# A change to a kernel

A Trainium2 kernel in Tile for eight cores. Each change is traced through the code before it is run; then its result is given, and at the end why.

## The reference

~~~python
import numpy as np
import jax
import jax.numpy as jnp
def _softmax(x, axis=-1):
    return jax.nn.softmax(x, axis=axis)
def _gelu(x):
    return jax.nn.gelu(x, approximate=True)
def _silu(x):
    return jax.nn.silu(x)
def _sigmoid(x):
    return jax.nn.sigmoid(x)
def _layernorm(x, axis=-1, eps=1e-05):
    m = jnp.mean(x, axis=axis, keepdims=True)
    v = jnp.var(x, axis=axis, keepdims=True)
    return (x - m) / jnp.sqrt(v + eps)
def _scatter_add(tgt, idx, src, axis=0):
    return tgt.at[idx].add(src)
def _segment_sum(src, seg, n):
    return jax.ops.segment_sum(src, seg, n)
kernel_name = 'mk_xattn_ffn_d1_seqx_r4_3297f5'
def setup_float32(seed: int=0):
    np.random.seed(seed)
    _w = jnp.asarray
    def _rec_inputs():
        import jax
        import jax.numpy as jnp
        _rk = jax.random.key(0)
        x = 7.22e-05 + 1 * jax.random.normal(jax.random.fold_in(_rk, 1), (32, 256, 256), jnp.float32)
        _lenS = 256 - jax.random.randint(jax.random.fold_in(_rk, 7), (32,), 0, max(1, 256 // 4) + 1, jnp.int32)
        _lenS2 = 77 - jax.random.randint(jax.random.fold_in(_rk, 8), (32,), 0, max(1, 77 // 4) + 1, jnp.int32)
        _ctx_1024P = jax.random.normal(jax.random.fold_in(_rk, 11), (32, 16, 256), jnp.float32)
        _ctx_1024c = jax.random.dirichlet(jax.random.fold_in(_rk, 511), 0.3 * jnp.ones((16,), jnp.float32), (32, 77))
        _ctx_1024t = jnp.einsum('bsk,bkd->bsd', _ctx_1024c, _ctx_1024P)
        _ctx_1024t = _ctx_1024t * jax.lax.rsqrt(jnp.mean(jnp.square(_ctx_1024t)) + 1e-12) * 0.953939
        ctx_1024 = 4.13588e-05 + 0.999923 * (_ctx_1024t + 0.3 * jax.random.normal(jax.random.fold_in(_rk, 611), (32, 77, 256), jnp.float32))
        return (x, ctx_1024)
    x, ctx_1024 = _rec_inputs()
    def _L0_xattn_setup():
        import jax, jax.numpy as jnp
        import numpy as np
        B, T, D, H = (4, 512, 256, 8)
        HD = D // H
        def _heads(t):
            b, t_, _ = t.shape
            return t.reshape(b, t_, H, HD).transpose(0, 2, 1, 3)
        key = jax.random.key(0)
        ks = jax.random.split(key, 10)
        s = 1.0 / np.sqrt(D)
        return {'x': jax.random.normal(ks[0], (B, T, D), jnp.float32), 'y': jax.random.normal(ks[1], (B, T, D), jnp.float32), 'Wq': jax.random.normal(ks[2], (D, D), jnp.float32) * s, 'bq': jnp.zeros((D,), jnp.float32), 'Wk': jax.random.normal(ks[3], (D, D), jnp.float32) * s, 'bk': jnp.zeros((D,), jnp.float32), 'Wv': jax.random.normal(ks[4], (D, D), jnp.float32) * s, 'bv': jnp.zeros((D,), jnp.float32), 'Wo': jax.random.normal(ks[5], (D, D), jnp.float32) * s, 'bo': jnp.zeros((D,), jnp.float32)}
    _L0_xattn_all = _L0_xattn_setup()
    _L0_xattn_in = {k: v for k, v in _L0_xattn_all.items() if k in ('Wq', 'bq', 'Wk', 'bk', 'Wv', 'bv', 'Wo', 'bo')}
    del _L0_xattn_all
    def _L0_ffn_setup():
        import jax, jax.numpy as jnp
        import numpy as np
        D_IN, D_HID = (256, 1024)
        def _ternary(key, shape):
            return jax.random.randint(key, shape, -1, 2).astype(jnp.float32)
        def _tlin(x, w, s):
            return jnp.einsum('bsi,oi->bso', x, w) * s
        key = jax.random.key(0)
        ks = jax.random.split(key, 12)
        inv = lambda fan: 1.0 / np.sqrt(fan).astype(np.float32)
        return {'x': jax.random.normal(ks[0], (4, 512, D_IN), dtype=jnp.float32), 'w1_w': _ternary(ks[1], (D_HID, D_IN)), 'w1_s': jax.random.uniform(ks[2], (D_HID,), dtype=jnp.float32) * inv(D_IN), 'w2_w': _ternary(ks[3], (D_HID, D_IN)), 'w2_s': jax.random.uniform(ks[4], (D_HID,), dtype=jnp.float32) * inv(D_IN), 'h1_w': _ternary(ks[5], (D_HID, D_HID)), 'h1_s': jax.random.uniform(ks[6], (D_HID,), dtype=jnp.float32) * inv(D_HID), 'h2_w': _ternary(ks[7], (D_HID, D_HID)), 'h2_s': jax.random.uniform(ks[8], (D_HID,), dtype=jnp.float32) * inv(D_HID), 'w3_w': _ternary(ks[9], (D_IN, D_HID)), 'w3_s': jax.random.uniform(ks[10], (D_IN,), dtype=jnp.float32) * inv(D_HID)}
    _L0_ffn_all = _L0_ffn_setup()
    _L0_ffn_in = {k: v for k, v in _L0_ffn_all.items() if k in ('w1_w', 'w1_s', 'w2_w', 'w2_s', 'h1_w', 'h1_s', 'h2_w', 'h2_s', 'w3_w', 'w3_s')}
    del _L0_ffn_all
    return {'x': x, 'ctx_1024': ctx_1024, 'L0_xattn_Wq': _L0_xattn_in['Wq'], 'L0_xattn_bq': _L0_xattn_in['bq'], 'L0_xattn_Wk': _L0_xattn_in['Wk'], 'L0_xattn_bk': _L0_xattn_in['bk'], 'L0_xattn_Wv': _L0_xattn_in['Wv'], 'L0_xattn_bv': _L0_xattn_in['bv'], 'L0_xattn_Wo': _L0_xattn_in['Wo'], 'L0_xattn_bo': _L0_xattn_in['bo'], 'L0_ffn_w1_w': _L0_ffn_in['w1_w'], 'L0_ffn_w1_s': _L0_ffn_in['w1_s'], 'L0_ffn_w2_w': _L0_ffn_in['w2_w'], 'L0_ffn_w2_s': _L0_ffn_in['w2_s'], 'L0_ffn_h1_w': _L0_ffn_in['h1_w'], 'L0_ffn_h1_s': _L0_ffn_in['h1_s'], 'L0_ffn_h2_w': _L0_ffn_in['h2_w'], 'L0_ffn_h2_s': _L0_ffn_in['h2_s'], 'L0_ffn_w3_w': _L0_ffn_in['w3_w'], 'L0_ffn_w3_s': _L0_ffn_in['w3_s']}
def reference_float32(x, ctx_1024, L0_xattn_Wq, L0_xattn_bq, L0_xattn_Wk, L0_xattn_bk, L0_xattn_Wv, L0_xattn_bv, L0_xattn_Wo, L0_xattn_bo, L0_ffn_w1_w, L0_ffn_w1_s, L0_ffn_w2_w, L0_ffn_w2_s, L0_ffn_h1_w, L0_ffn_h1_s, L0_ffn_h2_w, L0_ffn_h2_s, L0_ffn_w3_w, L0_ffn_w3_s):
    import jax
    import jax.numpy as jnp
    def _L0_xattn_ref(x, y, Wq, bq, Wk, bk, Wv, bv, Wo, bo):
        import jax, jax.numpy as jnp
        import numpy as np
        B, T, D, H = (4, 512, 256, 8)
        HD = D // H
        def _heads(t):
            b, t_, _ = t.shape
            return t.reshape(b, t_, H, HD).transpose(0, 2, 1, 3)
        Tq, Tk = (x.shape[1], y.shape[1])
        q = _heads(x @ Wq.T + bq)
        k = _heads(y @ Wk.T + bk)
        v = _heads(y @ Wv.T + bv)
        scale = 1.0 / np.sqrt(HD)
        logits = jnp.einsum('bhqd,bhkd->bhqk', q, k) * scale
        causal = jnp.triu(jnp.full((Tq, Tk), -jnp.inf, jnp.float32), k=1)
        logits = logits + causal
        attn = jax.nn.softmax(logits, axis=-1)
        ctx = jnp.einsum('bhqk,bhkd->bhqd', attn, v)
        ctx = ctx.transpose(0, 2, 1, 3).reshape(x.shape[0], Tq, D)
        out = ctx @ Wo.T + bo
        return out
    def _L0_ffn_ref(x, w1_w, w1_s, w2_w, w2_s, h1_w, h1_s, h2_w, h2_s, w3_w, w3_s):
        import jax, jax.numpy as jnp
        import numpy as np
        D_IN, D_HID = (256, 1024)
        def _ternary(key, shape):
            return jax.random.randint(key, shape, -1, 2).astype(jnp.float32)
        def _tlin(x, w, s):
            return jnp.einsum('bsi,oi->bso', x, w) * s
        h = jax.nn.silu(_tlin(x, w1_w, w1_s)) * _tlin(x, w2_w, w2_s)
        h = jax.nn.gelu(_tlin(h, h1_w, h1_s), approximate=False)
        h = jax.nn.gelu(_tlin(h, h2_w, h2_s), approximate=False)
        return _tlin(h, w3_w, w3_s)
    x = x + _L0_xattn_ref(_layernorm(x, axis=-1), ctx_1024, L0_xattn_Wq, L0_xattn_bq, L0_xattn_Wk, L0_xattn_bk, L0_xattn_Wv, L0_xattn_bv, L0_xattn_Wo, L0_xattn_bo)
    x = x + _L0_ffn_ref(_layernorm(x, axis=-1), L0_ffn_w1_w, L0_ffn_w1_s, L0_ffn_w2_w, L0_ffn_w2_s, L0_ffn_h1_w, L0_ffn_h1_s, L0_ffn_h2_w, L0_ffn_h2_s, L0_ffn_w3_w, L0_ffn_w3_s)
    return x
_drawn_inputs = setup_float32
def setup_float32(seed=0):
    import zlib
    import numpy as np
    out = dict(_drawn_inputs(seed))
    spreads = {'L0_xattn_bq': (0.0, 0.1),
     'L0_xattn_bk': (0.0, 0.1),
     'L0_xattn_bv': (0.0, 0.1),
     'L0_xattn_bo': (0.0, 0.1)}
    factors = {}
    for name, (base, spread) in spreads.items():
        noise = np.random.default_rng([zlib.crc32(name.encode()), seed]).standard_normal(out[name].shape)
        drawn = base * np.exp(spread * noise) if base else spread * noise
        out[name] = jnp.asarray(drawn.astype(out[name].dtype))
    for name, factor in factors.items():
        out[name] = (out[name] * factor).astype(out[name].dtype)
    return out
def setup_inputs():
    return {k: jnp.asarray(v).astype(jnp.bfloat16) for k, v in setup_float32(0).items()}
def reference(**inputs):
    out = reference_float32(**{k: v.astype(jnp.float32) for k, v in inputs.items()})
    return jax.tree.map(lambda v: v.astype(jnp.bfloat16), out)
~~~

## The kernel

This version passes the check below. Lines that stand in the diff are not repeated here, as marked.

~~~python
from concourse import mybir
import concourse.bass as bass
AF = mybir.ActivationFunctionType
# ... lines 4 to 15 stand in the diff
def input_shard_spec():
    return {
        "x": (ALL, None, None),
        "ctx_1024": (ALL, None, None),
        "L0_ffn_w1_w": (ALL, None),
        "L0_ffn_w1_s": (ALL,),
        "L0_ffn_w2_w": (ALL, None),
        "L0_ffn_w2_s": (ALL,),
        "L0_ffn_h1_w": (ALL, None),
        "L0_ffn_h1_s": (ALL,),
        "L0_ffn_h2_w": (ALL, None),
# ... lines 27 to 265 stand in the diff
                    nc.tensor.transpose(ps[:, k], ws[:, o + k * P:o + (k + 1) * P], ident[:])
                mt = cp.tile([P, nblk, P], BF, name=f"mine{pi}")
                (nc.vector.tensor_copy if pi % 2 else nc.scalar.copy)(out=mt[:], in_=ps[:])
                inc = coll.remote_dma_broadcast_einops(dst[:], mt[:], remote_sem=coll.sems[pi], repeat="R p k f -> S p R k f")
                mine.append((pi, inc, dst))
            ps = psf.tile([P, 256], BF, name="pw3", tag="f")
            for t in range(2):
                nc.tensor.transpose(ps[:, t * P:(t + 1) * P], w3s[:, t], ident[:])
            mt = cp.tile([P, 256], BF, name="mine3")
            nc.vector.tensor_copy(out=mt[:], in_=ps[:])
            inc = coll.remote_dma_broadcast_einops(w3a[:], mt[:], remote_sem=coll.sems[3], repeat="R p f -> S p R f")
# ... lines 277 to 287 stand in the diff
~~~

## The check

Each version is built for the chip and then run in the instruction-level simulator with its race detector on. The run must end, and the outputs must be finite and agree with the reference within bounds. A version can fail by a data race, a semaphore race, a deadlock, NaN or inf, wrong values, a read of memory that it has not written, or a refusal by the build. The simulator fills memory that was never written with NaN and refuses most reads of bytes that still belong to an earlier tile. Tile gives a tile its slot at its first write; tiles of one tag take their slots in the order in which the code first writes them, while other ready work may be reordered; a deadlock over slots is found when the kernel is built. The race detector takes semaphore waits and drains, with what follows from them, as order. Queue order serves between TensorE's matmuls and transposes, except in the row-tile case below; on another engine it does not order a compute instruction's write after an earlier compute instruction's read, whatever the distance. It also counts as data races, when nothing orders them, two engines on one PSUM bank and 32-partition quadrant, reads included; two matmuls from different row tiles of one tiling mode into one bank and quadrant; and two Pool instructions in which different Q7 cores both read or both write the same 16 partitions, the cores being counted from each operand's start partition. A wait on an engine's compute instruction covers its earlier compute instructions. Most reads of SBUF or PSUM bytes last written under another tensor's name are refused, padding included.

## Change 1, to the kernel above

~~~diff
--- before.py
+++ after.py
@@ -4,12 +4,16 @@
 ALU = mybir.AluOpType
 BF = mybir.dt.bfloat16
 F32 = mybir.dt.float32
+I32 = mybir.dt.int32
 AX = mybir.AxisListType
 ALL = ("core_a", "core_b", "hbm")
 P = 128
 NB = 4
 TK = 77
+KM = 64
+KR = TK - KM
 H = 8
+NR = H * KR
 NEG = -1.0e30
 EPS = 1e-5
 SCALE = 32.0 ** -0.5
@@ -27,239 +31,344 @@
         "L0_ffn_h2_s": (ALL,),
         "L0_ffn_w3_w": (None, ALL),
     }
+def _merge(main, side, ratio):
+    acc = 0.0
+    for _ in main:
+        acc += ratio
+        while acc >= 1.0 and side is not None:
+            acc -= 1.0
+            if next(side, "end") == "end":
+                side = None
+    if side is not None:
+        for _ in side:
+            pass
 def kernel(tc, ins, outs):
     nc = tc.nc
     out = outs[0]
     x_in = ins["x"]
     ctx_in = ins["ctx_1024"]
+    NT = 2 * NB
     with (
         tc.sbuf_pool(name="const", bufs=1) as cp,
         tc.sbuf_pool(name="work", bufs=2) as wp,
         tc.psum_pool(name="psf", bufs=4) as psf,
-        tc.psum_pool(name="pss", bufs=1) as pss,
+        tc.psum_pool(name="pss", bufs=2) as pss,
         tc.psum_pool(name="pst", bufs=2) as pst,
     ):
+        nc.scalar.preload_act_table_set("natural_log_exp_and_others")
         xs = cp.tile([P, NB, 2, 256], BF, name="xs")
         cx = cp.tile([TK, NB, 256], BF, name="cx")
-        wn = {}
-        nc.sync.dma_start(out=xs[:, 0], in_=x_in[0].rearrange("(t p) d -> p t d", p=P))
-        nc.scalar.dma_start(out=cx[:], in_=ctx_in.rearrange("b k d -> k b d"))
-        for i, n in enumerate(("Wq", "Wk", "Wv", "Wo")):
-            wn[n] = cp.tile([P, 2, 256], BF, name="n_" + n)
-            (nc.sync if i % 2 == 0 else nc.scalar).dma_start(
-                out=wn[n][:], in_=ins["L0_xattn_" + n].rearrange("(t p) d -> p t d", p=P))
-        bq = cp.tile([P, 2], BF, name="bq")
-        bk = cp.tile([P, 2], BF, name="bk")
-        nc.sync.dma_start(out=bq[:], in_=ins["L0_xattn_bq"].rearrange("(t p) -> p t", p=P))
-        nc.scalar.dma_start(out=bk[:], in_=ins["L0_xattn_bk"].rearrange("(t p) -> p t", p=P))
-        bv = cp.tile([TK, 256], BF, name="bv")
+        wn = {n: cp.tile([P, 2, 256], BF, name="n_" + n) for n in ("Wq", "Wk", "Wv", "Wo")}
+        bias = cp.tile([P, 3, 2], BF, name="bias")
         bo = cp.tile([P, 256], BF, name="bo")
-        nc.gpsimd.dma_start(out=bv[:], in_=ins["L0_xattn_bv"][:].partition_broadcast(TK))
-        nc.gpsimd.dma_start(out=bo[:], in_=ins["L0_xattn_bo"][:].partition_broadcast(P))
+        sc = cp.tile([P, 6], BF, name="sc")
         wnat = cp.tile([P, 2560], BF, name="wnat")
         w3nat = cp.tile([P, 2, P], BF, name="w3nat")
-        sc = cp.tile([P, 6], BF, name="sc")
         offs = {"w1": (0, 256), "w2": (256, 256), "h1": (512, 1024), "h2": (1536, 1024)}
+        def ldx(e, b):
+            e.dma_start(out=xs[:, b], in_=x_in[b].rearrange("(t p) d -> p t d", p=P))
+        def ldw(e, n):
+            e.dma_start(out=wn[n][:], in_=ins["L0_xattn_" + n].rearrange("(t p) d -> p t d", p=P))
+        def ldf(e, n):
+            o, w = offs[n]
+            e.dma_start(out=wnat[:, o:o + w], in_=ins[f"L0_ffn_{n}_w"][:])
+        ldx(nc.sync, 0)
+        ldw(nc.scalar, "Wk")
+        nc.sync.dma_start(out=cx[:], in_=ctx_in.rearrange("b k d -> k b d"))
+        ldw(nc.scalar, "Wq")
+        for i, n in enumerate(("bk", "bq", "bv")):
+            nc.gpsimd.dma_start(out=bias[:, i], in_=ins["L0_xattn_" + n].rearrange("(t p) -> p t", p=P))
+        ldw(nc.sync, "Wv")
+        ldw(nc.scalar, "Wo")
+        ldf(nc.sync, "w1")
+        ldf(nc.scalar, "w2")
         for i, n in enumerate(("w1", "w2", "h1", "h2")):
-            o, w = offs[n]
-            e = nc.sync if i % 2 == 0 else nc.scalar
-            e.dma_start(out=wnat[:, o:o + w], in_=ins[f"L0_ffn_{n}_w"][:])
-            e.dma_start(out=sc[:, i:i + 1], in_=ins[f"L0_ffn_{n}_s"].rearrange("(p o) -> p o", o=1))
+            (nc.sync if i % 2 == 0 else nc.scalar).dma_start(
+                out=sc[:, i:i + 1], in_=ins[f"L0_ffn_{n}_s"].rearrange("(p o) -> p o", o=1))
+        nc.sync.dma_start(out=bo[:], in_=ins["L0_xattn_bo"][:].partition_broadcast(P))
+        ldf(nc.sync, "h1")
+        ldf(nc.scalar, "h2")
         nc.sync.dma_start(out=w3nat[:], in_=ins["L0_ffn_w3_w"].rearrange("(t p) i -> p t i", p=P))
         nc.scalar.dma_start(out=sc[:, 4:6], in_=ins["L0_ffn_w3_s"].rearrange("(t p) -> p t", p=P))
         for b in range(1, NB):
-            nc.sync.dma_start(out=xs[:, b], in_=x_in[b].rearrange("(t p) d -> p t d", p=P))
-        ident = cp.tile([P, P], BF, name="ident")
-        nc.gpsimd.memset(ident[:], 1.0)
-        nc.gpsimd.affine_select(out=ident[:], in_=ident[:], pattern=[[-1, P]], compare_op=ALU.is_equal,
-                                fill=0.0, base=0, channel_multiplier=1)
-        mask = cp.tile([P, TK], F32, name="mask")
-        nc.gpsimd.memset(mask[:], 0.0)
-        nc.gpsimd.affine_select(out=mask[:], in_=mask[:], pattern=[[-1, TK]], compare_op=ALU.is_ge,
-                                fill=NEG, base=0, channel_multiplier=1)
-        kblk = cp.tile([P, 2, NB, 4, TK], BF, name="kblk")
-        nc.gpsimd.memset(kblk[:], 0.0)
-        vext = cp.tile([TK, NB, H, 33], BF, name="vext")
-        nc.gpsimd.memset(vext[:, :, :, 32:33], 1.0)
-        scf = cp.tile([P, 6], F32, name="scf")
-        bqf = cp.tile([P, 2], F32, name="bqf")
-        bkf = cp.tile([P, 2], F32, name="bkf")
-        nc.vector.tensor_copy(out=bqf[:], in_=bq[:])
-        nc.vector.tensor_copy(out=bkf[:], in_=bk[:])
-        nc.vector.tensor_copy(out=scf[:], in_=sc[:])
+            ldx(nc.sync, b)
         w12a = cp.tile([P, 8, 4, P], BF, name="w12a")
         h1a = cp.tile([P, 8, 8, P], BF, name="h1a")
         h2a = cp.tile([P, 8, 8, P], BF, name="h2a")
         w3a = cp.tile([P, 8, 256], BF, name="w3a")
-        oall = cp.tile([P, 8, NB, 2, 256], BF, name="oall")
-        I32 = mybir.dt.int32
-        def layernorm(dst, src, n=2):
-            st = wp.tile([P, n, 6], F32, name="st", bufs=4)
-            mv = wp.tile([P, n, 2], F32, name="mv", bufs=4)
-            for t in range(n):
-                nc.vector.bn_stats(out=st[:, t], in_=src[:, t])
+        oall = cp.tile([P, NT, 8, 256], BF, name="oall")
+        groups = [list(range(8))]
+        TG = [(0,), (1,), (2, 3), (4, 5), (6,), (7,)]
+        coll_cm = tc.collective(replica_groups=groups, shared_outs=[w12a[:], h1a[:], h2a[:], w3a[:], oall[:]],
+                                sems=4 + len(TG))
+        coll = coll_cm.__enter__()
+        ident = cp.tile([P, P], BF, name="ident")
+        nc.vector.memset(ident[:], 1.0)
+        nc.gpsimd.affine_select(out=ident[:], in_=ident[:], pattern=[[-1, P]], compare_op=ALU.is_equal,
+                                fill=0.0, base=0, channel_multiplier=1)
+        kblk = cp.tile([P, 2, NB, 4, TK], BF, name="kblk")
+        nc.vector.memset(kblk[:], 0.0)
+        mask = cp.tile([P, TK], F32, name="mask")
+        nc.vector.memset(mask[:], 0.0)
+        nc.gpsimd.affine_select(out=mask[:], in_=mask[:], pattern=[[-1, TK]], compare_op=ALU.is_ge,
+                                fill=NEG, base=0, channel_multiplier=1)
+        vm = cp.tile([P, NB, 4, 2, 33], BF, name="vm")
+        nc.gpsimd.memset(vm[:], 0.0)
+        nc.gpsimd.memset(vm[0:KM, :, :, 0, 32:33], 1.0)
+        nc.gpsimd.memset(vm[KM:P, :, :, 1, 32:33], 1.0)
+        bm = cp.tile([NR, H, 33], BF, name="bm")
+        nc.gpsimd.memset(bm[:], 1.0)
+        nc.gpsimd.affine_select(out=bm[:], in_=bm[:], pattern=[[-KR, H], [0, 33]], compare_op=ALU.is_ge,
+                                fill=0.0, base=0, channel_multiplier=1)
+        nc.gpsimd.affine_select(out=bm[:], in_=bm[:], pattern=[[KR, H], [0, 33]], compare_op=ALU.is_ge,
+                                fill=0.0, base=KR - 1, channel_multiplier=-1)
+        vr = cp.tile([NR, NB, H, 33], BF, name="vr")
+        for b in range(NB):
+            nc.gpsimd.tensor_copy(out=vr[:, b], in_=bm[:])
+        epst = cp.tile([P, 1], F32, name="epst")
+        nc.vector.memset(epst[:], EPS)
+        biasf = cp.tile([P, 3, 2], F32, name="biasf")
+        nc.vector.tensor_copy(out=biasf[:], in_=bias[:])
+        def ln_stats(srcs, act):
+            n = len(srcs)
+            st = wp.tile([P, 2, 6], F32, name="st", bufs=4)
+            mv = wp.tile([P, 2, 2], F32, name="mv", bufs=4)
+            for t, s_ in enumerate(srcs):
+                nc.vector.bn_stats(out=st[:, t], in_=s_)
                 nc.vector.bn_aggr(out=mv[:, t], in_=st[:, t])
-            v = wp.tile([P, n], F32, name="v", bufs=4)
-            s = wp.tile([P, n], I32, name="s", bufs=4)
-            y = wp.tile([P, n], I32, name="y", bufs=4)
-            a = wp.tile([P, n], F32, name="a", bufs=4)
-            yf = y[:].bitcast(F32)
-            nc.vector.tensor_scalar(out=v[:], in0=mv[:, :, 1], scalar1=EPS, scalar2=None, op0=ALU.add)
-            nc.vector.tensor_scalar(out=s[:], in0=v[:].bitcast(I32), scalar1=1, scalar2=None,
-                                    op0=ALU.logical_shift_right)
-            nc.vector.tensor_scalar(out=y[:], in0=s[:], scalar1=-1.0, scalar2=1597463007.0,
-                                    op0=ALU.mult, op1=ALU.add)
-            for _ in range(3):
-                nc.vector.scalar_tensor_tensor(out=a[:], in0=yf, scalar=-0.5, in1=yf, op0=ALU.mult, op1=ALU.mult)
-                nc.vector.tensor_tensor(out=a[:], in0=a[:], in1=v[:], op=ALU.mult)
-                nc.vector.scalar_tensor_tensor(out=yf, in0=a[:], scalar=1.5, in1=yf, op0=ALU.add, op1=ALU.mult)
-            for t in range(n):
-                nc.vector.tensor_scalar(out=dst[:, t], in0=src[:, t], scalar1=mv[:, t, 0:1], scalar2=yf[:, t:t + 1],
-                                        op0=ALU.subtract, op1=ALU.mult)
-        def transpose_in(dst, src):
-            ps = pst.tile([P, 2, 256], BF, name="pT", tag="t")
-            for t in range(2):
-                for k in range(2):
-                    nc.tensor.transpose(ps[:, k, t * P:(t + 1) * P], src[:, t, k * P:(k + 1) * P], ident[:])
-            nc.vector.tensor_copy(out=dst, in_=ps[:])
-        wT = {}
-        for n in ("Wq", "Wk", "Wv", "Wo"):
-            wT[n] = cp.tile([P, 2, 256], BF, name="t_" + n)
-            ps = pst.tile([P, 2, 256], BF, name="pT", tag="t")
+            y = wp.tile([P, 2], I32, name="y", bufs=4)
+            yf = y[:, 0:n].bitcast(F32)
+            a = wp.tile([P, 2], F32, name="a", bufs=4)[:, 0:n]
+            if act:
+                nc.scalar.activation(out=a, in_=mv[:, 0:n, 1], func=AF.Ln, bias=epst[:])
+                nc.scalar.activation(out=yf, in_=a, func=AF.Exp, scale=-0.5)
+            else:
+                v = wp.tile([P, 2], F32, name="v", bufs=4)[:, 0:n]
+                s = wp.tile([P, 2], I32, name="s", bufs=4)[:, 0:n]
+                nc.vector.tensor_scalar(out=v, in0=mv[:, 0:n, 1], scalar1=EPS, scalar2=None, op0=ALU.add)
+                nc.vector.tensor_scalar(out=s, in0=v.bitcast(I32), scalar1=1, scalar2=None,
+                                        op0=ALU.logical_shift_right)
+                nc.vector.tensor_scalar(out=y[:, 0:n], in0=s, scalar1=-1.0, scalar2=1597463007.0,
+                                        op0=ALU.mult, op1=ALU.add)
+                for _ in range(3):
+                    nc.vector.scalar_tensor_tensor(out=a, in0=yf, scalar=-0.5, in1=yf, op0=ALU.mult, op1=ALU.mult)
+                    nc.vector.tensor_tensor(out=a, in0=a, in1=v, op=ALU.mult)
+                    nc.vector.scalar_tensor_tensor(out=yf, in0=a, scalar=1.5, in1=yf, op0=ALU.add, op1=ALU.mult)
+            return mv, yf
+        def ln_apply(dst, src, mv, yf, t):
+            nc.vector.tensor_scalar(out=dst, in0=src, scalar1=mv[:, t, 0:1], scalar2=yf[:, t:t + 1],
+                                    op0=ALU.subtract, op1=ALU.mult)
+        def transp2(dst, src, eng):
+            ps = pst.tile([P, 2, P], BF, name="pT", tag="t")
+            for k in range(2):
+                nc.tensor.transpose(ps[:, k], src[:, k * P:(k + 1) * P], ident[:])
+            if eng is nc.scalar:
+                nc.scalar.copy(out=dst, in_=ps[:])
+            else:
+                nc.vector.tensor_copy(out=dst, in_=ps[:])
+        wT = {n: cp.tile([P, 2, 256], BF, name="t_" + n) for n in wn}
+        def wtrans(n):
+            ps = psf.tile([P, 2, 256], BF, name="pWT", tag="f")
             for t in range(2):
                 for k in range(2):
                     nc.tensor.transpose(ps[:, k, t * P:(t + 1) * P], wn[n][:, t, k * P:(k + 1) * P], ident[:])
             nc.scalar.copy(out=wT[n][:], in_=ps[:])
         cT = cp.tile([P, 2, NB, TK], BF, name="cT")
-        pc = pst.tile([P, 2, NB, 80], BF, name="pc", tag="t")
-        for b in range(NB):
+        cTm = cp.tile([P, 2, NB, 2, KM], BF, name="cTm")
+        cTr = cp.tile([P, 2, NB, H, KR], BF, name="cTr")
+        def ctx_T(bs):
+            n = len(bs)
+            pc = psf.tile([P, 2, NB, 80], BF, name="pc", tag="f")
+            for i, b in enumerate(bs):
+                for k in range(2):
+                    nc.tensor.transpose(pc[:, k, i, 0:TK], cx[:, b, k * P:(k + 1) * P], ident[0:TK, 0:TK])
+            nc.vector.tensor_copy(out=cT[:, :, bs[0]:bs[0] + n], in_=pc[:, :, 0:n, 0:TK])
+            e = nc.vector if bs[0] == 0 else nc.gpsimd
+            for b in bs:
+                e.tensor_copy(out=cTm[:, :, b], in_=cT[:, :, b, 0:KM].unsqueeze(2).to_broadcast([P, 2, 2, KM]))
+                e.tensor_copy(out=cTr[:, :, b], in_=cT[:, :, b, KM:TK].unsqueeze(2).to_broadcast([P, 2, H, KR]))
+        def kproj(bs):
+            b0, n = bs[0], len(bs)
+            for m in range(2):
+                pk = psf.tile([P, NB, TK], F32, name="pk", tag="f")
+                for k in range(2):
+                    nc.tensor.matmul(pk[:, 0:n], wT["Wk"][:, k, m * P:(m + 1) * P], cT[:, k, b0:b0 + n],
+                                     start=k == 0, stop=k == 1)
+                for j in range(4):
+                    r = slice(32 * j, 32 * j + 32)
+                    if j % 2:
+                        nc.scalar.activation(out=kblk[r, m, b0:b0 + n, j, :], in_=pk[r, 0:n], func=AF.Identity,
+                                             bias=biasf[r, 0, m:m + 1])
+                    else:
+                        nc.vector.tensor_scalar(out=kblk[r, m, b0:b0 + n, j, :], in0=pk[r, 0:n],
+                                                scalar1=biasf[r, 0, m:m + 1], scalar2=None, op0=ALU.add)
+        def vproj(b):
+            pv = psf.tile([P, 2, 256], F32, name="pv", tag="f")
             for k in range(2):
-                nc.tensor.transpose(pc[:, k, b, 0:TK], cx[:, b, k * P:(k + 1) * P], ident[0:TK, 0:TK])
-        nc.vector.tensor_copy(out=cT[:], in_=pc[:, :, :, 0:TK])
-        for m in range(2):
-            pk = pst.tile([P, NB, TK], F32, name="pk", tag="t")
+                nc.tensor.matmul(pv[:, 0], cTm[:, k, b].rearrange("p i k -> p (i k)"),
+                                 wT["Wv"][:, k], start=k == 0, stop=k == 1)
             for k in range(2):
-                nc.tensor.matmul(pk[:], wT["Wk"][:, k, m * P:(m + 1) * P], cT[:, k],
+                nc.tensor.matmul(pv[0:NR, 1], cTr[:, k, b].rearrange("p h k -> p (h k)"),
+                                 wT["Wv"][:, k], start=k == 0, stop=k == 1)
+            pm = pv[:, 0].rearrange("p (c i d) -> p c i d", i=2, d=32)
+            nc.vector.tensor_copy(out=vm[0:KM, b, :, 0, 0:32], in_=pm[0:KM, :, 0])
+            nc.vector.tensor_copy(out=vm[KM:P, b, :, 1, 0:32], in_=pm[KM:P, :, 1])
+            nc.vector.tensor_tensor(out=vr[:, b, :, 0:32], in0=pv[0:NR, 1].rearrange("p (h d) -> p h d", d=32),
+                                    in1=bm[:, :, 0:32], op=ALU.mult)
+        cvec = cp.tile([P, 256], F32, name="cvec")
+        def cvec_proj():
+            ps = psf.tile([P, 256], F32, name="pcv", tag="f")
+            for k in range(2):
+                nc.tensor.matmul(ps[:], bias[:, 2, k:k + 1].to_broadcast([P, P]), wT["Wo"][:, k],
                                  start=k == 0, stop=k == 1)
-            for j in range(4):
-                nc.vector.tensor_scalar(
-                    out=kblk[32 * j:32 * j + 32, m, :, j, :], in0=pk[32 * j:32 * j + 32],
-                    scalar1=bkf[32 * j:32 * j + 32, m:m + 1], scalar2=None, op0=ALU.add)
-        for b in range(NB):
-            pv = pst.tile([TK, 256], F32, name="pv", tag="t")
-            for k in range(2):
-                nc.tensor.matmul(pv[:], cT[:, k, b], wT["Wv"][:, k], start=k == 0, stop=k == 1)
-            nc.vector.tensor_tensor(
-                out=vext[:, b, :, 0:32], in0=pv[:].rearrange("p (h d) -> p h d", d=32),
-                in1=bv[:].rearrange("p (h d) -> p h d", d=32), op=ALU.add)
+            nc.vector.tensor_tensor(out=cvec[:], in0=ps[:], in1=bo[:], op=ALU.add)
         x1s = {}
         xT1s = {}
-        def attention(b):
-            xb = wp.tile([P, 2, 256], F32, name="xb")
-            for t in range(2):
-                nc.gpsimd.tensor_tensor(out=xb[:, t], in0=xs[:, b, t], in1=bo[:], op=ALU.add)
-            xh = wp.tile([P, 2, 256], BF, name="xh")
-            layernorm(xh, xs[:, b])
-            xT = wp.tile([P, 2, 256], BF, name="xT")
-            transpose_in(xT[:], xh)
-            qT = wp.tile([P, 2, 256], BF, name="qT")
-            for m in range(2):
-                pq = pst.tile([P, 256], F32, name="pq", tag="t")
-                for k in range(2):
-                    nc.tensor.matmul(pq[:], wT["Wq"][:, k, m * P:(m + 1) * P], xT[:, k], start=k == 0, stop=k == 1)
-                nc.vector.tensor_scalar(out=qT[:, m], in0=pq[:], scalar1=bqf[:, m:m + 1], scalar2=None, op0=ALU.add)
-            x1 = wp.tile([P, 2, 256], F32, name="x1", bufs=3)
-            x1s[b] = x1
-            xh1 = wp.tile([P, 2, 256], BF, name="xh1")
-            for t in range(2):
-                S = pss.tile([P, 2, 512], F32, name="S")
+        def attention(ts, act):
+            b = ts[0] // 2
+            n = len(ts)
+            srcs = [xs[:, b, t % 2] for t in ts]
+            mv, yf = ln_stats(srcs, act)
+            xh = wp.tile([P, 2, 256], BF, name="xh", bufs=3)
+            for i in range(n):
+                ln_apply(xh[:, i], srcs[i], mv, yf, i)
+            yield
+            xT = [None] * n
+            qT = [None] * n
+            for i in range(n):
+                xT[i] = wp.tile([P, 2, P], BF, name="xT", bufs=4)
+                transp2(xT[i][:], xh[:, i], nc.vector)
+                yield
+            for i in range(n):
+                pq = pst.tile([P, 2, P], F32, name="pq", tag="t")
                 for m in range(2):
-                    nc.tensor.matmul(S[:, m, 0:4 * TK], qT[:, m, t * P:(t + 1) * P],
-                                     kblk[:, m, b].rearrange("p j k -> p (j k)"), start=True, stop=True)
-                Sv = S[:, :, 0:4 * TK].rearrange("p m (j k) -> p m j k", k=TK)
-                if t == 0:
-                    mb = mask[:].unsqueeze(1).unsqueeze(1).to_broadcast([P, 2, 4, TK])
-                    nc.vector.tensor_tensor(out=Sv, in0=Sv, in1=mb, op=ALU.add)
-                mx = wp.tile([P, 2, 4, 1], F32, name="mx")
-                nc.vector.tensor_reduce(out=mx[:].rearrange("p m j o -> p m (j o)"), in_=Sv, axis=AX.X, op=ALU.max)
-                Sm = wp.tile([P, 2, 4, TK], BF, name="Sm")
-                nc.vector.tensor_tensor(out=Sm[:], in0=Sv, in1=mx[:].to_broadcast([P, 2, 4, TK]), op=ALU.subtract)
-                Pm = wp.tile([P, H, TK], BF, name="Pm")
-                nc.scalar.activation(out=Pm[:].rearrange("p h k -> p (h k)"),
-                                     in_=Sm[:].rearrange("p m j k -> p (m j k)"), func=AF.Exp, scale=SCALE)
-                pP = pst.tile([TK, H, P], BF, name="pP", tag="t")
-                for h in range(H):
-                    nc.tensor.transpose(pP[:, h], Pm[:, h], ident[:])
-                PT = wp.tile([TK, H, P], BF, name="PT")
-                nc.scalar.copy(out=PT[:], in_=pP[:])
+                    for k in range(2):
+                        nc.tensor.matmul(pq[:, m], wT["Wq"][:, k, m * P:(m + 1) * P], xT[i][:, k],
+                                         start=k == 0, stop=k == 1)
+                qT[i] = wp.tile([P, 2, P], BF, name="qT", bufs=4)
+                nc.vector.tensor_tensor(out=qT[i][:], in0=pq[:], in1=biasf[:, 1].unsqueeze(2).to_broadcast([P, 2, P]),
+                                        op=ALU.add)
+                yield
+            Pm = [wp.tile([P, H, KM], BF, name="Pm", bufs=4) for i in range(n)]
+            Pr = [wp.tile([P, H, KR], BF, name="Pr", bufs=4) for i in range(n)]
+            for i in range(n):
+                Sm = wp.tile([P, H, TK], BF, name="Sm", bufs=3)
+                for m in range(2):
+                    S = pss.tile([P, 4, TK], F32, name="S")
+                    nc.tensor.matmul(S[:], qT[i][:, m], kblk[:, m, b], start=True, stop=True)
+                    if ts[i] % 2 == 0:
+                        nc.vector.tensor_tensor(out=S[:], in0=S[:], in1=mask[:].unsqueeze(1).to_broadcast([P, 4, TK]),
+                                                op=ALU.add)
+                    mx = wp.tile([P, 4, 1], F32, name="mx", bufs=4)
+                    nc.vector.tensor_reduce(out=mx[:, :, 0], in_=S[:], axis=AX.X, op=ALU.max)
+                    hs = slice(4 * m, 4 * m + 4)
+                    nc.vector.tensor_tensor(out=Sm[:, hs], in0=S[:], in1=mx[:].to_broadcast([P, 4, TK]), op=ALU.subtract)
+                    nc.scalar.activation(out=Pm[i][:, hs], in_=Sm[:, hs, 0:KM], func=AF.Exp, scale=SCALE)
+                    yield
+                nc.scalar.activation(out=Pr[i][:], in_=Sm[:, :, KM:TK], func=AF.Exp, scale=SCALE)
+            x1 = wp.tile([P, 2, 256], F32, name="x1", bufs=4)
+            for i in range(n):
+                xb = wp.tile([P, 256], F32, name="xb", bufs=4)
+                nc.gpsimd.tensor_tensor(out=xb[:], in0=srcs[i], in1=cvec[:], op=ALU.add)
+                pP = pst.tile([P, 5, P], BF, name="pP", tag="t")
+                for c in range(4):
+                    nc.tensor.transpose(pP[:, c], Pm[i][:, 2 * c:2 * c + 2].rearrange("p h k -> p (h k)"), ident[:])
+                nc.tensor.transpose(pP[0:NR, 4], Pr[i][:].rearrange("p h k -> p (h k)"), ident[:])
+                PT = wp.tile([P, 5, P], BF, name="PT", bufs=3)
+                nc.scalar.copy(out=PT[:, 0:4], in_=pP[:, 0:4])
+                nc.vector.tensor_copy(out=PT[0:NR, 4], in_=pP[0:NR, 4])
+                yield
                 pO = pst.tile([P, H, 33], F32, name="pO", tag="t")
-                for h in range(H):
-                    nc.tensor.matmul(pO[:, h], PT[:, h], vext[:, b, h], start=True, stop=True)
-                rz = wp.tile([P, H, 1], F32, name="rz")
+                nc.tensor.matmul(pO[:], PT[0:NR, 4], vr[:, b], start=True, stop=False, skip_group_check=True)
+                for c in range(4):
+                    nc.tensor.matmul(pO[:, 2 * c:2 * c + 2], PT[:, c], vm[:, b, c], start=False, stop=c == 3,
+                                     skip_group_check=True)
+                rz = wp.tile([P, H, 1], F32, name="rz", bufs=3)
                 nc.vector.reciprocal(out=rz[:], in_=pO[:, :, 32:33])
-                O = wp.tile([P, H, 32], BF, name="O")
+                O = wp.tile([P, H, 32], BF, name="O", bufs=3)
                 nc.vector.tensor_tensor(out=O[:], in0=pO[:, :, 0:32], in1=rz[:].to_broadcast([P, H, 32]), op=ALU.mult)
-                pOT = pst.tile([P, 2, P], BF, name="pOT", tag="t")
-                Of = O[:].rearrange("p h d -> p (h d)")
-                for k in range(2):
-                    nc.tensor.transpose(pOT[:, k], Of[:, k * P:(k + 1) * P], ident[:])
-                OT = wp.tile([P, 2, P], BF, name="OT")
-                nc.scalar.copy(out=OT[:], in_=pOT[:])
+                yield
+                OT = wp.tile([P, 2, P], BF, name="OT", bufs=3)
+                transp2(OT[:], O[:].rearrange("p h d -> p (h d)"), nc.scalar)
+                yield
                 py = pst.tile([P, 256], F32, name="py", tag="t")
                 for k in range(2):
                     nc.tensor.matmul(py[:], OT[:, k], wT["Wo"][:, k], start=k == 0, stop=k == 1)
-                nc.vector.tensor_tensor(out=x1[:, t], in0=py[:], in1=xb[:, t], op=ALU.add)
-            layernorm(xh1, x1)
-            xT1 = wp.tile([P, 2, 256], BF, name="xT1")
-            xT1s[b] = xT1
-            transpose_in(xT1[:], xh1)
-        def ffn(b, coll, recv):
-            xT1 = xT1s[b]
-            x1 = x1s[b]
-            hT = wp.tile([P, 8, 256], BF, name="hT")
-            for mp in range(4):
-                p1 = psf.tile([P, 2, 256], F32, name="p1", tag="f")
-                p2 = psf.tile([P, 2, 256], F32, name="p2", tag="f")
+                nc.vector.tensor_tensor(out=x1[:, i], in0=py[:], in1=xb[:], op=ALU.add)
+                yield
+            mv, yf = ln_stats([x1[:, i] for i in range(n)], act)
+            xh1 = wp.tile([P, 2, 256], BF, name="xh1", bufs=3)
+            xT1 = wp.tile([P, 2, n * P], BF, name=f"xT1_{n}", bufs=3)
+            for i in range(n):
+                ln_apply(xh1[:, i], x1[:, i], mv, yf, i)
+                transp2(xT1[:, :, i * P:(i + 1) * P], xh1[:, i], nc.vector)
+                yield
+            x1s[ts] = x1
+            xT1s[ts] = xT1
+        sem_i = [4]
+        def ffn(ts):
+            n = len(ts)
+            N = n * P
+            G = 4 // n
+            xT1 = xT1s[ts]
+            x1 = x1s[ts]
+            hT = wp.tile([P, 8, N], BF, name="hT", tag="hg", bufs=5)
+            for mp in range(8 // G):
+                p1 = psf.tile([P, G, N], F32, name="p1", tag="f")
+                p2 = psf.tile([P, G, N], F32, name="p2", tag="f")
                 for pp, w0 in ((p1, 0), (p2, 2)):
-                    for i in range(2):
+                    for i in range(G):
                         for k in range(2):
-                            nc.tensor.matmul(pp[:, i], w12a[:, 2 * mp + i, w0 + k], xT1[:, k], start=k == 0, stop=k == 1)
-                sl = wp.tile([P, 2, 256], BF, name="sl")
-                nc.scalar.activation(out=sl[:], in_=p1[:], func=AF.Silu)
-                nc.vector.tensor_tensor(out=hT[:, 2 * mp:2 * mp + 2], in0=sl[:], in1=p2[:], op=ALU.mult)
+                            nc.tensor.matmul(pp[:, i], w12a[:, G * mp + i, w0 + k], xT1[:, k], start=k == 0, stop=k == 1)
+                ms = slice(G * mp, G * mp + G)
+                th = wp.tile([P, G, N], BF, name="th", tag="th", bufs=3)
+                nc.scalar.activation(out=th[:], in_=p1[:], func=AF.Tanh, scale=0.5)
+                u = wp.tile([P, G, N], F32, name="u", tag="u", bufs=3)
+                nc.vector.scalar_tensor_tensor(out=u[:], in0=th[:], scalar=1.0, in1=p1[:], op0=ALU.add, op1=ALU.mult)
+                nc.vector.tensor_tensor(out=hT[:, ms], in0=u[:], in1=p2[:], op=ALU.mult)
+                yield
             cur = hT
             for nm, wa in (("g1", h1a), ("g2", h2a)):
-                g = wp.tile([P, 8, 256], BF, name=nm)
-                for mp in range(4):
-                    p1 = psf.tile([P, 2, 256], F32, name="p1", tag="f")
-                    for i in range(2):
+                g = wp.tile([P, 8, N], BF, name="g", tag="hg", bufs=5)
+                for mp in range(8 // G):
+                    p1 = psf.tile([P, G, N], F32, name="p1", tag="f")
+                    for i in range(G):
                         for k in range(8):
-                            nc.tensor.matmul(p1[:, i], wa[:, 2 * mp + i, k], cur[:, k], start=k == 0, stop=k == 7)
-                    nc.scalar.activation(out=g[:, 2 * mp:2 * mp + 2], in_=p1[:], func=AF.Gelu)
+                            nc.tensor.matmul(p1[:, i], wa[:, G * mp + i, k], cur[:, k], start=k == 0, stop=k == 7)
+                        if i % G == G // 2 - 1:
+                            yield
+                    nc.scalar.activation(out=g[:, G * mp:G * mp + G], in_=p1[:], func=AF.Gelu)
+                    yield
                 cur = g
-            ob = wp.tile([P, 2, 256], BF, name="ob")
+            ob = wp.tile([P, n, 256], BF, name=f"ob{n}")
             p3 = psf.tile([P, 2, 256], F32, name="p3", tag="f")
-            for t in range(2):
+            for t in range(n):
                 for k in range(8):
                     nc.tensor.matmul(p3[:, t], cur[:, k, t * P:(t + 1) * P], w3a[:, k], start=k == 0, stop=k == 7)
-            nc.vector.tensor_tensor(out=ob[:], in0=p3[:], in1=x1[:], op=ALU.add)
-            inc = coll.remote_dma_broadcast_einops(oall[:, :, b], ob[:], remote_sem=recv, repeat="R p t f -> S p R t f")
-            coll.wait_inc(recv, inc, acquire=[oall[:, :, b]])
-            ov = out.rearrange("(r b) (t p) d -> b t p r d", b=NB, p=P)
-            for t in range(2):
-                (nc.sync if t == 0 else nc.scalar).dma_start(out=ov[b, t], in_=oall[:, :, b, t])
-        groups = [list(range(8))]
-        with tc.collective(replica_groups=groups, shared_outs=[w12a[:], h1a[:], h2a[:], w3a[:], oall[:]], sems=8) as coll:
-            ws = cp.tile([P, 2560], BF, name="ws")
+                yield
+            nc.vector.tensor_tensor(out=ob[:], in0=p3[:, 0:n], in1=x1[:, 0:n], op=ALU.add)
+            recv = coll.sems[sem_i[0]]
+            sem_i[0] += 1
+            dst = oall[:, ts[0]:ts[0] + n]
+            inc = coll.remote_dma_broadcast_einops(dst, ob[:], remote_sem=recv, repeat="R p t f -> S p t R f")
+            coll.wait_inc(recv, inc, acquire=[dst])
+            ov = out.rearrange("(r q) t d -> r q t d", r=8).rearrange("r q (t p) d -> (q t) p r d", p=P)
+            for t in ts:
+                (nc.sync if t % 2 == 0 else nc.scalar).dma_start(out=ov[t], in_=oall[:, t])
+        scf = cp.tile([P, 6], F32, name="scf")
+        ws = cp.tile([P, 2560], BF, name="ws")
+        w3s = cp.tile([P, 2, P], BF, name="w3s")
+        mine = []
+        def wprep():
+            nc.gpsimd.tensor_copy(out=scf[:], in_=sc[:])
+            nc.gpsimd.tensor_scalar(out=scf[:, 1:2], in0=scf[:, 1:2], scalar1=0.5, scalar2=None, op0=ALU.mult)
             for i, n in enumerate(("w1", "w2", "h1", "h2")):
                 o, w = offs[n]
-                nc.vector.tensor_scalar(out=ws[:, o:o + w], in0=wnat[:, o:o + w], scalar1=scf[:, i:i + 1],
+                nc.gpsimd.tensor_scalar(out=ws[:, o:o + w], in0=wnat[:, o:o + w], scalar1=scf[:, i:i + 1],
                                         scalar2=None, op0=ALU.mult)
-            w3s = cp.tile([P, 2, P], BF, name="w3s")
             for t in range(2):
-                nc.vector.tensor_scalar(out=w3s[:, t], in0=w3nat[:, t], scalar1=scf[:, 4 + t:5 + t],
+                nc.gpsimd.tensor_scalar(out=w3s[:, t], in0=w3nat[:, t], scalar1=scf[:, 4 + t:5 + t],
                                         scalar2=None, op0=ALU.mult)
-            mine = []
             for pi, (o, nblk, dst) in enumerate(((0, 4, w12a), (512, 8, h1a), (1536, 8, h2a))):
                 ps = psf.tile([P, nblk, P], BF, name=f"pw{pi}", tag="f")
                 for k in range(nblk):
@@ -277,11 +386,39 @@
             mine.append((3, inc, w3a))
             for pi, inc, dst in mine:
                 coll.wait_inc(coll.sems[pi], inc, acquire=[dst[:]])
-            attention(0)
-            attention(1)
-            ffn(0, coll, coll.sems[4])
-            attention(2)
-            ffn(1, coll, coll.sems[5])
-            attention(3)
-            ffn(2, coll, coll.sems[6])
-            ffn(3, coll, coll.sems[7])
+        def run(g):
+            for _ in g:
+                pass
+        def chain(*gs):
+            for g in gs:
+                yield from g
+        def kv(bs):
+            ctx_T(bs)
+            yield
+            kproj(bs)
+            yield
+            for b in bs:
+                vproj(b)
+                yield
+        a0 = attention((1,), True)
+        next(a0)
+        wtrans("Wk")
+        ctx_T([0])
+        wtrans("Wq")
+        kproj([0])
+        next(a0)
+        wtrans("Wv")
+        wtrans("Wo")
+        cvec_proj()
+        vproj(0)
+        a1 = attention((0,), True)
+        run(a0)
+        run(a1)
+        wprep()
+        _merge(chain(ffn((1,)), ffn((0,))), chain(kv([1, 2, 3]), attention((2, 3), False)), 1.1)
+        _merge(ffn((2, 3)), attention((4, 5), False), 0.9)
+        _merge(ffn((4, 5)), attention((6, 7), False), 0.9)
+        _merge(chain(ffn((6, 7)) if False else iter(())), iter(()), 1)
+        TG7 = (6, 7)
+        run(ffn(TG7))
+        coll_cm.__exit__(None, None, None)
~~~

### Trace

1. Hunks in order.
   - Constants: `KM=64`, `KR=13`, `NR=104`.
   - `_merge`: interleaves two Python generators.
   - Pools: `pss` gets `bufs=2`.
   - Loads: reordered; `bias` [P,3,2] replaces bq/bk/bv.
   - Collective: entered by hand, `sems=4 + len(TG)` = 10; `oall` becomes [P,8,8,256].
   - Constant tiles: `vm`, `bm`, `vr`, `epst`, `biasf`.
   - LayerNorm: gains an Ln/Exp form.
   - K/V projection: `cTm`, `cTr`, `cvec`.
   - Attention: generator per one or two row tiles, `S` per half, `pP` [P,5,P], `pO` accumulated.
   - FFN: generator, Tanh in place of Silu, new output view.
   - `wprep`: scaling moves to Pool. The tail holds the driver.

2. PSUM space. `psf` 4 + `pss` 2 + `pst` 2 = 8 banks. The largest tiles are `p1` [P,G,N] F32 with G*N=512 (2048 B), `pv` 2048 B and `pw1` 8*128*2 = 2048 B. `S` is 4*77*4 = 1232 B, `pP` 1280 B, `pO` 1056 B. Each fits one bank.

3. SBUF, rounded to 32 B. In `const`: loads through `w3nat` and `sc` take 16448; `w12a`, `h1a`, `h2a`, `w3a` 45056; `oall` 32768 gives 94272. `ident`, `kblk`, `mask`, `vm`, `bm`, `vr`, `epst`, `biasf` bring 104608. `wT`, `cT`, `cTm`, `cTr`, `cvec` bring 114688, and `scf`, `ws`, `w3s` and the `mine` tiles 125984. In `work`: statistics 896, attention tiles and `x1`/`xT1` 43008, `hg` 5*4096 = 20480, `th` 3072, `u` 6144, `ob` 3072, so 76672. The total is 202656 against about 212992 usable. It fits with some 10 KB spare.

4. Do the driver's generators read names not yet set? `next(a0)` runs LayerNorm; the second runs the transposes, needing `ident` only. `wtrans("Wk")`, `wtrans("Wq")`, `kproj([0])`, `wtrans("Wo")`, `cvec_proj()` and `vproj(0)` all precede `run(a0)`, which first touches `wT["Wq"]`, `kblk`, `cvec`, `vm`, `vr`. `kv([1, 2, 3])` precedes `attention((2, 3))` in one chain. `_merge` drains its side, so `xT1s[(2,3)]`, then (4,5), then (6,7), exist before their `ffn`. The `if False` line merges empty iterators. Closed.

5. Slots under interleaving. First merge: main yields 11+11, side 5+19. `p1` stays open across `if i % G == G // 2 - 1: yield`; the side then opens one of `pc`, `pk`, `pv` and consumes it before its own yield, so two of four `f` slots are held. Only attention uses `pst` and `S`, and `pq`, `pP`, `pO`, `py` are consumed before the next yield. `hg` holds the current input and output, 2 of 5. `x1` has 5 writes over 4 slots; the fifth, (6,7), needs (1,), whose `ffn` ended two merges before. `xT1_2` has three tiles in three slots. No slot cycle results.

6. The V split. `cTm[:, k, b]` flattened is (i,k) = 128 stationary columns, so `pv[:, 0]` holds keys 0..63 twice. `vm[0:KM,...,0]` takes head 2c and `vm[KM:P,...,1]` head 2c+1, matching rows of transposed `Pm[:, 2c:2c+2]`. Zeros elsewhere come from `nc.gpsimd.memset(vm[:], 0.0)`. For the rest, row h*13+k: the two selects keep p-13h>=0 and 13h+12-p>=0, so row 0 gives h=0, row 52 h=4, row 103 h=7. `vr` starts as `bm`, so column 32 holds the mask of ones, and columns 0:32 are `pv*bm`. `PT[0:NR, 4]` and `vr[:, b]` both have 104 partitions; row 104 up of `PT[:, 4]` is unwritten and never read.

7. Accumulation bits in `pO`. The first matmul has `start=True` over all 264 columns and 128 partitions, setting every bit. The four later ones, `start=False`, each add on 66 columns, 2c:2c+2. No other `start` touches that bank between them. By the Trainium skill's PSUM page an unflagged matmul adds where the bit is set, so this is right. In `pv`, group 2's `start` clears bits only after group 1 is complete.

8. Do two engines meet on one bank? `nc.scalar.copy(out=PT[:, 0:4], in_=pP[:, 0:4])` and `nc.vector.tensor_copy(out=PT[0:NR, 4], in_=pP[0:NR, 4])` read one bank, which would collide. Both act on one PSUM tensor, and Tile's bank tracker serializes such pairs. In `kproj` ScalarE and VectorE read different quadrants of `pk`, under the same tracker. In the FFN Tanh and the `u` instruction both read `p1`, but `u` needs `th`.

9. Pool cores. `nc.gpsimd.memset(vm[KM:P, :, :, 1, 32:33], 1.0)` starts at partition 64, so cores 0..3 write where cores 4..7 wrote in `memset(vm[:], 0.0)`, on the same bytes. Without a wait this is a race; the Trainium skill's GPSIMD page says consecutive Pool instructions are no barrier between cores. The pair is a write-after-write on one tile, and Tile tracks that hazard and generates the semaphores. It closes on that, with some remaining doubt about same-engine waits. The `scf` and `ws` chain starts at partition 0 throughout, keeping cores aligned.

10. Bias algebra. Softmax rows sum to one after `rz`, so bv may move to the output: `cvec = bv @ Wo.T + bo`, from a stationary `bias[:, 2, k:k+1].to_broadcast([P, P])`. The load order bk, bq, bv matches `biasf[r, 0]` and `biasf[:, 1]`. The causal mask applies when `ts[i] % 2 == 0`; odd tiles have rows 128 and up, past 77 keys.

11. FFN algebra. silu(z) = 0.5*z*(1+tanh(z/2)). `u=(th+1)*p1`, times `p2`, with 0.5 in `scf[:, 1:2]`, which is w2's scale. Each VectorE instruction has one PSUM input. A bf16 `th` costs about 2^-9 absolute, comparable to the other bf16 roundings. In LayerNorm exp(-0.5*ln(var+eps)) is the inverse root, and `epst` is written first.

12. Odd transposes. `pc` takes 77 bf16 columns in an 80-wide run; the padding half-word falls in column 77, which `pc[:, :, 0:n, 0:TK]` does not read.

13. Output and semaphores. `dst = oall[:, t0:t0+n]` is [P,n,8,256], matching `"S p t R f"`. `ov` merges (q t) with strides 65536 and 32768, so `ov[t]` is [128,8,256], as is `oall[:, t]`. Five FFN calls use `sems[4]`..`sems[8]`, one each; index 9 stays unused. Each store follows `wait_inc(..., acquire=[dst])`. `wprep` waits for all weights before any `ffn`.

14. Weighing. No certain fault was met. The riskiest new access is the Pool memset of `vm[KM:P]` over the full one, closed by Tile's write-after-write tracking; next is the `pP` read by two engines, closed by bank tracking. `preload_act_table_set` and the by-hand collective are small build risks. The forecast is a pass.

Verdict before the run: it passes the check (chance of passing: 77 in 100).

### Result

The version passed the check.

## Why change 1 passed

A near version produced NaN or inf:

~~~text
concourse.bass_interp.WorkerFailure: Worker process crashed during simulation: 1 (exit code 1), 3 (exit code 1), 4 (exit code 1), 5 (exit code 1), 6 (exit code 1), 7 (exit code 1), 8 (exit code 1)
Worker 1 raised bass_rust.NonfiniteError: rz_388 has 12288 nonfinite elements, 37.5%
(The other workers' errors are in this exception's `raised`, and on stderr.)
~~~

From that version to this one:

~~~diff
--- before.py
+++ after.py
@@ -280,8 +280,8 @@
                 yield
                 pO = pst.tile([P, H, 33], F32, name="pO", tag="t")
+                nc.tensor.matmul(pO[:], PT[0:NR, 4], vr[:, b], start=True, stop=False, skip_group_check=True)
                 for c in range(4):
-                    nc.tensor.matmul(pO[:, 2 * c:2 * c + 2], PT[:, c], vm[:, b, c], start=True, stop=False,
+                    nc.tensor.matmul(pO[:, 2 * c:2 * c + 2], PT[:, c], vm[:, b, c], start=False, stop=c == 3,
                                      skip_group_check=True)
-                nc.tensor.matmul(pO[:], PT[0:NR, 4], vr[:, b], start=False, stop=True, skip_group_check=True)
                 rz = wp.tile([P, H, 1], F32, name="rz", bufs=3)
                 nc.vector.reciprocal(out=rz[:], in_=pO[:, :, 32:33])
~~~

The place where this could most easily break is `pO`, whose bank is built from one full-width and four partial-width matmuls. The passing code issues `matmul(pO[:], PT[0:NR, 4], vr[:, b], start=True, ...)` first. It sets the written-bits of all 264 columns. The four `start=False` matmuls then each add on 66 columns.

The rule is on the Trainium skill's PSUM page: a starting matmul clears the bits of its whole bank in the quadrants written, and an unflagged one adds only where a bit is set.

The near version gave `start=True` to each of the four 66-column matmuls. Each cleared the bits of the previous ones, so after the last only heads 6 and 7 had bits set. The closing full-width matmul therefore overwrote heads 0 to 5 with the remainder keys' share, including the denominator in column 32.

In the tile with the causal mask, rows 0 to 63 see none of keys 64 to 76. That share is 0 there, and `reciprocal` gives inf. The count fits: 6 of 8 heads times 64 of 128 rows is 37.5%. The number 12288 is 6 * 64 * 32, likely counted at the read `rz[:].to_broadcast([P, H, 32])`.

The two PSUM readers of `pP` are kept apart by Tile's same-bank serialization.

On a chip. No chip run of this version is shown, and a pass in the simulator leaves that open.

The trace in hindsight. The forecast was right. Step 7 decided it: the `start=True` matmul goes first over all 264 columns, and no other start touches that bank before the four additions. It did not spell out the failing order that the near run shows. One sentence of step 13 is inexact: `wprep` does not itself wait for the weights, since `coll.wait_inc` there only declares the coming counts, and it is the later reads of each acquired weight buffer in `ffn` that wait. The conclusion of that step stands.

The result settles, for this checker, step 9's doubt about the `vm[KM:P]` memset after the full one, step 8's two readers of `pP`, and step 14's build risks of `preload_act_table_set` and the hand-entered collective. Steps 8 and 9 rested on Tile's tracking rather than on printed waits.

To carry over. When matmuls of different column widths accumulate into one result in a PSUM bank, follow the written-bits after every `start=True`: give it only to the first matmul, and see that each later one finds the bits set on the columns where it must add. A masked tile may turn a lost partial sum into a zero denominator.
